# A change to a kernel

A Trainium2 kernel in Tile for eight cores. Each change is traced through the code before it is run; then its result is given, and at the end why.

## The inputs

From the reference program:

~~~python
kernel_name = 'mk_prb_d1_jaxref_r8_709e4a'
_drawn_inputs = setup_float32
def setup_float32(seed: int=0):
    np.random.seed(seed)
    _w = jnp.asarray
    def _L0_attn_setup():
        import jax, jax.numpy as jnp
        import numpy as np
        B, S, D = (4, 256, 256)
        H, HD = (16, 128)
        key = jax.random.key(0)
        ks = jax.random.split(key, 5)
        sd = 1.0 / np.sqrt(D)
        return {'hidden_states': jax.random.normal(ks[0], (B, S, D), dtype=jnp.float32), 'Wq': jax.random.uniform(ks[1], (D, H * HD), jnp.float32, -sd, sd), 'Wk': jax.random.uniform(ks[2], (D, H * HD), jnp.float32, -sd, sd), 'Wv': jax.random.uniform(ks[3], (D, H * HD), jnp.float32, -sd, sd), 'Wo': jax.random.uniform(ks[4], (H * HD, D), jnp.float32, -sd, sd)}
    _L0_attn_in = _L0_attn_setup()
    def _L0_ffn_setup():
        import jax, jax.numpy as jnp
        import numpy as np
        HID = 256
        INTER = 1024
        NEXP = 8
        TOPK = 2
        EPS = 1e-05
        def _mock_fused_moe(x, selected_experts, routing_weights, expert_weight):
            y = jnp.einsum('bsh,hd->bsd', x, expert_weight)
            scale = routing_weights.sum(axis=-1, keepdims=True)
            return y * scale
        key = jax.random.key(0)
        ks = jax.random.split(key, 6)
        s = lambda fan_in: 1.0 / np.sqrt(fan_in)
        return {'hidden_states': jax.random.normal(ks[0], (4, 512, HID), dtype=jnp.float32), 'gate_w': jax.random.uniform(ks[1], (HID, NEXP), jnp.float32, -s(HID), s(HID)), 'up_w': jax.random.uniform(ks[2], (HID, INTER), jnp.float32, -s(HID), s(HID)), 'down_w': jax.random.uniform(ks[3], (INTER, HID), jnp.float32, -s(INTER), s(INTER)), 'expert_weight': jax.random.normal(ks[4], (HID, HID), dtype=jnp.float32), 'ln_gamma': jnp.ones((HID,), jnp.float32), 'ln_beta': jnp.zeros((HID,), jnp.float32)}
    _L0_ffn_in = _L0_ffn_setup()
    _d = {'L0_attn_hidden_states': _L0_attn_in['hidden_states'], 'L0_attn_Wq': _L0_attn_in['Wq'], 'L0_attn_Wk': _L0_attn_in['Wk'], 'L0_attn_Wv': _L0_attn_in['Wv'], 'L0_attn_Wo': _L0_attn_in['Wo'], 'L0_ffn_gate_w': _L0_ffn_in['gate_w'], 'L0_ffn_up_w': _L0_ffn_in['up_w'], 'L0_ffn_down_w': _L0_ffn_in['down_w'], 'L0_ffn_expert_weight': _L0_ffn_in['expert_weight'], 'L0_ffn_ln_gamma': _L0_ffn_in['ln_gamma'], 'L0_ffn_ln_beta': _L0_ffn_in['ln_beta']}
    _x0 = _d['L0_attn_hidden_states']
    _d['L0_attn_hidden_states'] = jax.random.normal(jax.random.fold_in(jax.random.key(0), 1), (4, 1024, 256), dtype=_x0.dtype)
    del _x0
    return _d
def setup_float32(seed=0):
    import zlib
    import numpy as np
    out = dict(_drawn_inputs(seed))
    spreads = {'L0_ffn_ln_gamma': (1.0, 0.2), 'L0_ffn_ln_beta': (0.0, 0.1)}
    factors = {}
    for name, (base, spread) in spreads.items():
        noise = np.random.default_rng([zlib.crc32(name.encode()), seed]).standard_normal(out[name].shape)
        drawn = base * np.exp(spread * noise) if base else spread * noise
        out[name] = jnp.asarray(drawn.astype(out[name].dtype))
    for name, factor in factors.items():
        out[name] = (out[name] * factor).astype(out[name].dtype)
    return out
def setup_inputs():
    return {k: jnp.asarray(v).astype(jnp.bfloat16) for k, v in setup_float32(0).items()}
~~~

## The kernel

This version passes the check below.

~~~python
from contextlib import ExitStack
import concourse.bass as bass
from concourse import mybir
from concourse.libnrt import (
    PhysicalAddress,
    get_dma_mask_from_physical,
    logical_to_physical_core_id,
)
BF = mybir.dt.bfloat16
F32 = mybir.dt.float32
ACTF = mybir.ActivationFunctionType
ALU = mybir.AluOpType
POOL = mybir.EngineType.Pool
PE = mybir.EngineType.PE
S = 1024
NT = 8
D = 256
NH = 8
HD = 128
CH = 512
SCALE = HD ** -0.5
EPS = 1e-5
ALL = [list(range(8))]
def input_shard_spec():
    return {
        "L0_attn_hidden_states": (("core_a", "core_b"), None, None),
        "L0_attn_Wq": (None, "hbm"),
        "L0_attn_Wk": (None, "hbm"),
        "L0_attn_Wv": (None, "hbm"),
        "L0_attn_Wo": ("hbm", None),
    }
def rank0_phys(arm):
    lg, node = arm.logical, arm.node_id_4
    return logical_to_physical_core_id(lg % 128 - lg % 8, node & 1, trn_type="TRN2")
def send_to_rank0(tc, cc, sem, slot_ap, part):
    for arm in tc.SwitchCoreId([POOL]):
        target = rank0_phys(arm)
        pa = PhysicalAddress.from_phys(target)
        cc.remote_dma(
            slot_ap(arm.logical % 8), part, remote_sem=sem, pid=pa.pnc,
            routing_id=arm.pa.rid, dma_engine_mask=get_dma_mask_from_physical(arm.pa.phys, target),
        )
def wait_on_rank0(tc, cc, sem, recv):
    for arm in tc.SwitchCoreId([POOL]):
        if arm.logical % 8 == 0:
            target = rank0_phys(arm)
            total = 0
            for r in range(8):
                src = logical_to_physical_core_id(arm.logical % 128 + r, arm.node_id_4 & 1, trn_type="TRN2")
                total += bin(get_dma_mask_from_physical(src, target)).count("1")
            cc.wait_inc(sem, total, acquire=[recv])
def kernel(tc, ins, outs):
    nc = tc.nc
    x = ins["L0_attn_hidden_states"]
    out = outs[0]
    wq, wk, wv, wo = (ins["L0_attn_W" + c] for c in "qkvo")
    with ExitStack() as es:
        const = es.enter_context(tc.sbuf_pool(name="const", bufs=1))
        work = es.enter_context(tc.sbuf_pool(name="work", bufs=3))
        ps = es.enter_context(tc.psum_pool(name="ps", bufs=1))
        nc.scalar.preload_act_table_set("natural_log_exp_and_others")
        xt = const.tile([128, NT, D], BF, name="xt")
        def load_x(t):
            nc.sync.dma_start(out=xt[:, t:t + 2, :], in_=x[0, t * 128:(t + 2) * 128, :].rearrange("(t p) d -> p t d", p=128))
        def weight(eng, name, w, parts=1):
            t = const.tile([128, w.shape[0] // 128, w.shape[1]], BF, name=name)
            n = w.shape[1] // parts
            for i in range(parts):
                eng.dma_start(out=t[:, :, i * n:(i + 1) * n], in_=w[:, i * n:(i + 1) * n].rearrange("(k p) n -> p k n", p=128))
            return t
        load_x(0)
        load_x(2)
        wv_s = weight(nc.scalar, "wv_s", wv, 2)
        wq_s = weight(nc.sync, "wq_s", wq)
        wk_s = weight(nc.scalar, "wk_s", wk)
        load_x(4)
        load_x(6)
        pid = nc.partition_id()
        half = pid % 2
        epst = const.tile([128, 1], F32, name="epst")
        nc.vector.memset(epst[:], EPS)
        warm = const.tile([128, 512], BF, name="warm")
        nc.vector.memset(warm[:], 0.0)
        ident = const.tile([128, 128], BF, name="ident")
        nc.gpsimd.memset(ident[:], 1.0)
        nc.gpsimd.affine_select(out=ident[:], in_=ident[:], pattern=[[1, 128]], compare_op=ALU.is_equal, fill=0.0, base=0, channel_multiplier=-1)
        vaug = const.tile([128, NT, NH, 130], BF, name="vaug")
        nc.gpsimd.memset(vaug[:, :, :, 128:130], 1.0)
        resf = const.tile([128, NT, 256], BF, name="resf")
        nc.gpsimd.memset(resf[:].bitcast(F32), 0.0)
        recv0 = const.tile([128, 8, 4, 256], BF, name="recv0")
        recv1 = const.tile([128, 4, 8, 256], BF, name="recv1")
        nc.gpsimd.memset(recv0[:].bitcast(F32), 0.0)
        nc.gpsimd.memset(recv1[:].bitcast(F32), 0.0)
        cc = es.enter_context(tc.collective(replica_groups=ALL, shared_outs=[recv0[:], recv1[:]], sems=5))
        xnT = const.tile([128, 2, S], BF, name="xnT")
        xfT = const.tile([128, 2, 512], BF, name="xfT")
        qT = const.tile([128, NH, S], BF, name="qT")
        kT = const.tile([128, NH, S], BF, name="kT")
        oT = const.tile([128, NH, S], BF, name="oT")
        hT = const.tile([128, 8, 512], BF, name="hT")
        part = const.tile([128, NT, 256], BF, name="part")
        def bank(tag, dt=F32, cols=512):
            bufs = {"sp": 3, "op": 2, "pj": 2}[tag]
            return ps.tile([128, cols], dt, name=tag, tag=tag, bufs=bufs)
        tpb = ps.tile([128, 4, 256], BF, name="tpb")
        tpn = [0]
        def tslot():
            tpn[0] += 1
            return tpb[:, tpn[0] % 4, :]
        es.enter_context(tc.manual_schedule(engines={PE, POOL}))
        w_ps = bank("sp")
        for _ in range(6):
            nc.tensor.matmul(w_ps[:], lhsT=warm[:, 0:128], rhs=warm[:], start=True, stop=True)
        def rstd_of(var_ap, n, tag):
            r = work.tile([128, n], F32, name=tag)
            nc.scalar.activation(out=r[:], in_=var_ap, func=ACTF.Ln, bias=epst[:])
            nc.scalar.activation(out=r[:], in_=r[:], func=ACTF.Exp, scale=-0.5)
            return r
        def layernorm(t0, n):
            mv = work.tile([128, n, 2], F32, name=f"mv{n}")
            for i in range(n):
                st = work.tile([128, 6], F32, name="st")
                nc.vector.bn_stats(out=st[:], in_=xt[:, t0 + i, :])
                nc.vector.bn_aggr(out=mv[:, i, :], in_=st[:])
            r = rstd_of(mv[:, :, 1], n, f"rs{n}")
            xns = []
            for i in range(n):
                xn = work.tile([128, D], BF, name="xn", bufs=8)
                nc.vector.tensor_scalar(out=xn[:], in0=xt[:, t0 + i, :], scalar1=mv[:, i, 0:1], scalar2=r[:, i:i + 1], op0=ALU.subtract, op1=ALU.mult)
                xns.append(xn)
            return xns
        def ln_tr(t, xn):
            pt = tslot()
            for k in range(2):
                nc.tensor.transpose(pt[:, k * 128:(k + 1) * 128], xn[:, k * 128:(k + 1) * 128], ident[:])
            nc.vector.tensor_copy(out=xnT[:, :, t * 128:(t + 1) * 128], in_=pt.rearrange("p (k q) -> p k q", k=2))
        def proj_qk(w_s, dst, h, c, eng):
            p = bank("pj")
            for k in range(2):
                nc.tensor.matmul(p[:], lhsT=w_s[:, k, h * 128:(h + 1) * 128], rhs=xnT[:, k, c * CH:(c + 1) * CH], start=k == 0, stop=k == 1)
            eng(out=dst[:, h, c * CH:(c + 1) * CH], in_=p[:])
        def proj_v(t, g, eng=None):
            p = bank("pj")
            for k in range(2):
                nc.tensor.matmul(p[:], lhsT=xnT[:, k, t * 128:(t + 1) * 128], rhs=wv_s[:, k, g * 512:(g + 1) * 512], start=k == 0, stop=k == 1)
            (eng or nc.scalar.copy)(out=vaug[:, t, g * 4:(g + 1) * 4, 0:128], in_=p[:].rearrange("p (h d) -> p h d", h=4))
        def score_groups(c):
            d = 4 * c
            return [[(j, 0)] for j in range(d)] + [[(d, 0)], [(d + 1, 1), (d + 3, 3)], [(d + 2, 2)]]
        def scores(h, c, g, blocks):
            sp = bank("sp")
            pt = work.tile([128, CH], BF, name="pt", tag="pt", bufs=16)
            o = 0
            for (j, q0) in g:
                w = CH - q0 * 128
                nc.tensor.matmul(sp[:, o:o + w], lhsT=kT[:, h, j * 128:(j + 1) * 128], rhs=qT[:, h, c * CH + q0 * 128:(c + 1) * CH], start=True, stop=True)
                for q in range(q0, 4):
                    blocks[j, q] = pt[:, o + (q - q0) * 128:o + (q - q0 + 1) * 128]
                o += w
            nc.scalar.activation(out=pt[:, 0:o], in_=sp[:, 0:o], func=ACTF.Exp, scale=SCALE)
            for (j, q0) in g:
                if j >= 4 * c:
                    b = blocks[j, q0]
                    nc.gpsimd.affine_select(out=b, in_=b, pattern=[[1, 128]], compare_op=ALU.is_ge, fill=0.0, base=0, channel_multiplier=-1)
        opt = {}
        def pv(h, c, q, blocks):
            if q % 2 == 0:
                opt[h, c] = bank("op")
            op = opt[h, c][:].rearrange("p (i n) -> p i n", i=2)
            for j in range(4 * c + q + 1):
                nc.tensor.matmul(op[:, q % 2, 0:129], lhsT=blocks[j, q], rhs=vaug[:, j, h, 0:129], start=j == 0, stop=j == 4 * c + q)
            if q % 2 == 0:
                return
            rl = work.tile([128, 2], F32, name="rl")
            nc.vector.reciprocal(out=rl[:], in_=op[:, :, 128])
            ob = work.tile([128, 2, 128], BF, name="ob", bufs=4)
            nc.vector.tensor_tensor(out=ob[:], in0=op[:, :, 0:128], in1=rl[:].unsqueeze(2).broadcast_to([128, 2, 128]), op=ALU.mult)
            def tr():
                tp = tslot()
                for i in range(2):
                    nc.tensor.transpose(tp[:, i * 128:(i + 1) * 128], ob[:, i, :], ident[:])
                q0 = (4 * c + q - 1) * 128
                nc.vector.tensor_copy(out=oT[:, h, q0:q0 + 256], in_=tp)
            late.append([2, tr])
        def ffn_in(c):
            nc.vector.tensor_copy(out=xfT[:, :, c * 256:(c + 1) * 256], in_=xnT[:, :, bass.ds(c * 512 + half * 256, 256)])
        def ffn_up(c, m0):
            cs = slice(c * 256, (c + 1) * 256)
            p = bank("pj")
            for i in range(2):
                m = m0 + i
                for k in range(2):
                    nc.tensor.matmul(p[:, i * 256:(i + 1) * 256], lhsT=up_s[:, k, m * 128:(m + 1) * 128], rhs=xfT[:, k, cs], start=k == 0, stop=k == 1)
            r = work.tile([128, 512], BF, name="relu")
            nc.scalar.activation(out=r[:], in_=p[:], func=ACTF.Relu)
            r3 = r[:].rearrange("p (i n) -> p i n", i=2)
            nc.vector.tensor_tensor(out=hT[:, m0:m0 + 2, cs], in0=r3, in1=r3, op=ALU.mult)
        moes = {}
        def ffn_moe(t):
            p = bank("pj")
            for k in range(2):
                nc.tensor.matmul(p[:, 0:264], lhsT=xfT[:, k, t * 128:(t + 1) * 128], rhs=eg_s[:, k, :], start=k == 0, stop=k == 1)
            top = work.tile([128, 8], F32, name="top")
            nc.vector.max(out=top[:], in_=p[:, 256:264])
            sc = work.tile([128, 1], F32, name="sc")
            nc.vector.tensor_tensor(out=sc[:], in0=top[:, 0:1], in1=top[:, 1:2], op=ALU.add)
            moes[t] = work.tile([128, 256], F32, name="moe", bufs=4)
            nc.scalar.activation(out=moes[t][:], in_=p[:, 0:256], func=ACTF.Copy, scale=sc[:])
        def ffn_down(t):
            p = bank("pj")
            for m in range(8):
                nc.tensor.matmul(p[:, 0:256], lhsT=hT[:, m, t * 128:(t + 1) * 128], rhs=dn_s[:, m, :], start=m == 0, stop=m == 7)
            y = work.tile([128, 256], F32, name="y")
            nc.vector.tensor_tensor(out=y[:], in0=p[:, 0:256], in1=moes[t][:], op=ALU.add)
            st = work.tile([128, 6], F32, name="st2")
            mv = work.tile([128, 2], F32, name="mv2")
            nc.vector.bn_stats(out=st[:], in_=y[:])
            nc.vector.bn_aggr(out=mv[:], in_=st[:])
            r = rstd_of(mv[:, 1:2], 1, "rs1")
            nc.vector.tensor_scalar(out=y[:], in0=y[:], scalar1=mv[:, 0:1], scalar2=r[:], op0=ALU.subtract, op1=ALU.mult)
            nc.gpsimd.tensor_tensor(out=y[:], in0=y[:], in1=gam[:], op=ALU.mult)
            nc.gpsimd.tensor_tensor(out=y[:], in0=y[:], in1=bet[:], op=ALU.add)
            nc.vector.tensor_tensor(out=resf[:, bass.ds((t // 2) * 4 + half * 2 + t % 2, 1), :], in0=y[:].unsqueeze(1), in1=xf[:, t:t + 1, :], op=ALU.add)
        wop = {}
        def wo_tile(t, hs, tag="pj"):
            if 0 in hs:
                wop[t] = bank(tag)
            for h in hs:
                nc.tensor.matmul(wop[t][:, 0:256], lhsT=oT[:, h, t * 128:(t + 1) * 128], rhs=wo_s[:, h, :], start=h == 0, stop=h == NH - 1)
            if NH - 1 in hs:
                nc.vector.tensor_tensor(out=part[:, t, :], in0=wop[t][:, 0:256], in1=resf[:, t, :], op=ALU.add)
        def out_tiles(t0, n, eng):
            for t in range(t0, t0 + n):
                o = work.tile([128, 4, 256], BF, name="fin", bufs=4)
                r = recv0[:, :, t, :] if t < 4 else recv1[:, t - 4, :, :]
                r = r.rearrange("p (b s) d -> p b s d", s=2)
                eng.tensor_tensor(out=o[:], in0=r[:, :, 0, :], in1=r[:, :, 1, :], op=ALU.add)
                nc.sync.dma_start(out=out[:, t * 128:(t + 1) * 128, :].rearrange("b p d -> p b d"), in_=o[:])
        late = []
        def run(atom):
            atom()
            for e in late:
                e[0] -= 1
            while late and late[0][0] < 0:
                late.pop(0)[1]()
        def flush():
            while late:
                late.pop(0)[1]()
        def mix(ss, os):
            done = 0
            for i, s in enumerate(ss):
                run(s)
                upto = (i + 1) * len(os) // len(ss)
                for o in os[done:upto]:
                    run(o)
                done = upto
        vcopy, acopy = nc.vector.tensor_copy, nc.scalar.copy
        P = lambda f, *a: (lambda: f(*a))
        xn = layernorm(0, 2)
        ln_tr(0, xn[0])
        ln_tr(1, xn[1])
        xn += layernorm(2, 2)
        proj_v(0, 0)
        proj_v(0, 1)
        ln_tr(2, xn[2])
        proj_v(1, 0)
        proj_v(1, 1)
        ln_tr(3, xn[3])
        eg_s = const.tile([128, 2, 264], BF, name="eg_s")
        nc.sync.dma_start(out=eg_s[:, :, 0:256], in_=ins["L0_ffn_expert_weight"][:, :].rearrange("(k p) n -> p k n", p=128))
        nc.sync.dma_start(out=eg_s[:, :, 256:264], in_=ins["L0_ffn_gate_w"][:, :].rearrange("(k p) n -> p k n", p=128))
        up_s = weight(nc.sync, "up_s", ins["L0_ffn_up_w"])
        dn_s = weight(nc.sync, "dn_s", ins["L0_ffn_down_w"])
        gam = const.tile([128, 256], BF, name="gam")
        bet = const.tile([128, 256], BF, name="bet")
        nc.sync.dma_start(out=gam[:], in_=ins["L0_ffn_ln_gamma"][:].partition_broadcast(128))
        nc.sync.dma_start(out=bet[:], in_=ins["L0_ffn_ln_beta"][:].partition_broadcast(128))
        wo_s = weight(nc.sync, "wo_s", wo)
        xf = const.tile([128, 4, D], BF, name="xf")
        for c in range(2):
            nc.sync.dma_start(
                out=xf[:, 2 * c:2 * c + 2, :],
                in_=x[0, bass.ds(c * 512 + half * 256, 256), :].rearrange("(t p) d -> p t d", p=128),
            )
        proj_v(2, 0)
        proj_v(2, 1)
        proj_qk(wq_s, qT, 0, 0, vcopy)
        proj_qk(wk_s, kT, 0, 0, acopy)
        xn += layernorm(4, 4)
        proj_v(3, 0)
        proj_v(3, 1)
        prev = None
        fill = [P(ln_tr, 4, xn[4]), P(ln_tr, 5, xn[5]), P(ln_tr, 6, xn[6]), P(ln_tr, 7, xn[7])]
        ffn_in(0)
        f2 = [P(ffn_up, 0, 0), P(ffn_up, 0, 2), P(ffn_up, 0, 4), P(ffn_up, 0, 6), P(ffn_moe, 0), P(ffn_moe, 1), P(ffn_down, 0), P(ffn_down, 1)]
        f3 = [P(proj_v, t, g) for t in range(4, 8) for g in range(2)]
        fill += [a for ab in zip(f3, f2) for a in ab]
        per = -(-len(fill) // NH)
        for h in range(NH):
            blocks = {}
            ss = [P(scores, h, 0, g, blocks) for g in score_groups(0)]
            nh, ncn = (h + 1, 0) if h + 1 < NH else (0, 1)
            os = [P(proj_qk, wq_s, qT, nh, ncn, vcopy), P(proj_qk, wk_s, kT, nh, ncn, acopy)]
            os += fill[h * per:(h + 1) * per]
            if prev is not None:
                os += [P(pv, h - 1, 0, q, prev) for q in range(4)]
            mix(ss, os)
            prev = blocks
        ffn_in(1)
        fills = {
            2: [P(wo_tile, t, range(NH)) for t in range(0, 2)],
            3: [P(wo_tile, t, range(NH)) for t in range(2, 4)] + [lambda: send_to_rank0(tc, cc, cc.sems[0], lambda r: recv0[:, r, :, :], part[:, 0:4, :])],
            4: [P(ffn_up, 1, 0), P(ffn_up, 1, 2)],
            5: [P(ffn_up, 1, 4), P(ffn_up, 1, 6)],
            6: [P(ffn_moe, 2), P(ffn_moe, 3), P(ffn_down, 2), P(ffn_down, 3)],
            7: [lambda: wait_on_rank0(tc, cc, cc.sems[0], recv0[:]), lambda: out_tiles(0, 4, nc.gpsimd)],
        }
        pc = (NH - 1, 0)
        for h in range(NH):
            blocks = {}
            ss = [P(scores, h, 1, g, blocks) for g in score_groups(1)]
            os = []
            if h + 1 < NH:
                os += [P(proj_qk, wq_s, qT, h + 1, 1, vcopy), P(proj_qk, wk_s, kT, h + 1, 1, vcopy)]
            os += fills.get(h, [])
            os += [P(pv, pc[0], pc[1], q, prev) for q in range(4)]
            mix(ss, os)
            prev, pc = blocks, (h, 1)
        L = range(NH - 1)
        run(P(wo_tile, 4, L, "pj"))
        pv(NH - 1, 1, 0, prev)
        pv(NH - 1, 1, 1, prev)
        run(P(wo_tile, 5, L, "pj"))
        pv(NH - 1, 1, 2, prev)
        pv(NH - 1, 1, 3, prev)
        run(P(wo_tile, 6, L, "sp"))
        run(P(wo_tile, 7, L, "sp"))
        flush()
        for t in range(4, 8):
            wo_tile(t, [NH - 1])
        for t in range(4, 8):
            send_to_rank0(tc, cc, cc.sems[t - 3], lambda r: recv1[:, t - 4, r, :], part[:, t, :])
        for t in range(4, 8):
            wait_on_rank0(tc, cc, cc.sems[t - 3], recv1[:, t - 4, :, :])
            out_tiles(t, 1, nc.vector)
~~~

## The check

Each version is built for the chip and then run in the instruction-level simulator with its race detector on. The run must end, and the outputs must be finite and agree with the reference within bounds. A version can fail by a data race, a semaphore race, a deadlock, NaN or inf, wrong values, a read of memory that it has not written, or a refusal by the build. The simulator fills memory that was never written with NaN and refuses most reads of bytes that still belong to an earlier tile. Tile gives a tile its slot at its first write; tiles of one tag take their slots in the order in which the code first writes them, while other ready work may be reordered; a deadlock over slots is found when the kernel is built.

## Change 1, to the kernel above

~~~diff
--- before.py
+++ after.py
@@ -12,6 +12,7 @@
 ALU = mybir.AluOpType
 POOL = mybir.EngineType.Pool
 PE = mybir.EngineType.PE
+DVE = mybir.EngineType.DVE
 S = 1024
 NT = 8
 D = 256
@@ -68,13 +69,11 @@
             for i in range(parts):
                 eng.dma_start(out=t[:, :, i * n:(i + 1) * n], in_=w[:, i * n:(i + 1) * n].rearrange("(k p) n -> p k n", p=128))
             return t
-        load_x(0)
-        load_x(2)
+        for t in range(0, NT, 2):
+            load_x(t)
         wv_s = weight(nc.scalar, "wv_s", wv, 2)
         wq_s = weight(nc.sync, "wq_s", wq)
         wk_s = weight(nc.scalar, "wk_s", wk)
-        load_x(4)
-        load_x(6)
         pid = nc.partition_id()
         half = pid % 2
         epst = const.tile([128, 1], F32, name="epst")
@@ -108,7 +107,8 @@
         def tslot():
             tpn[0] += 1
             return tpb[:, tpn[0] % 4, :]
-        es.enter_context(tc.manual_schedule(engines={PE, POOL}))
+        prelude = tc.manual_schedule(engines={PE, POOL, DVE})
+        prelude.__enter__()
         w_ps = bank("sp")
         for _ in range(6):
             nc.tensor.matmul(w_ps[:], lhsT=warm[:, 0:128], rhs=warm[:], start=True, stop=True)
@@ -182,7 +182,7 @@
                     nc.tensor.transpose(tp[:, i * 128:(i + 1) * 128], ob[:, i, :], ident[:])
                 q0 = (4 * c + q - 1) * 128
                 nc.vector.tensor_copy(out=oT[:, h, q0:q0 + 256], in_=tp)
-            late.append([2, tr])
+            late.append([3, tr])
         def ffn_in(c):
             nc.vector.tensor_copy(out=xfT[:, :, c * 256:(c + 1) * 256], in_=xnT[:, :, bass.ds(c * 512 + half * 256, 256)])
         def ffn_up(c, m0):
@@ -257,7 +257,8 @@
                 done = upto
         vcopy, acopy = nc.vector.tensor_copy, nc.scalar.copy
         P = lambda f, *a: (lambda: f(*a))
-        xn = layernorm(0, 2)
+        xn = layernorm(0, 1)
+        xn += layernorm(1, 1)
         ln_tr(0, xn[0])
         ln_tr(1, xn[1])
         xn += layernorm(2, 2)
@@ -287,9 +288,12 @@
         proj_v(2, 1)
         proj_qk(wq_s, qT, 0, 0, vcopy)
         proj_qk(wk_s, kT, 0, 0, acopy)
-        xn += layernorm(4, 4)
+        xn += layernorm(4, 2)
         proj_v(3, 0)
         proj_v(3, 1)
+        xn += layernorm(6, 2)
+        prelude.__exit__(None, None, None)
+        es.enter_context(tc.manual_schedule(engines={PE, POOL}))
         prev = None
         fill = [P(ln_tr, 4, xn[4]), P(ln_tr, 5, xn[5]), P(ln_tr, 6, xn[6]), P(ln_tr, 7, xn[7])]
         ffn_in(0)
@@ -314,7 +318,7 @@
             4: [P(ffn_up, 1, 0), P(ffn_up, 1, 2)],
             5: [P(ffn_up, 1, 4), P(ffn_up, 1, 6)],
             6: [P(ffn_moe, 2), P(ffn_moe, 3), P(ffn_down, 2), P(ffn_down, 3)],
-            7: [lambda: wait_on_rank0(tc, cc, cc.sems[0], recv0[:]), lambda: out_tiles(0, 4, nc.gpsimd)],
+            7: [lambda: wait_on_rank0(tc, cc, cc.sems[0], recv0[:]), lambda: out_tiles(0, 4, nc.vector)],
         }
         pc = (NH - 1, 0)
         for h in range(NH):
@@ -328,14 +332,10 @@
             mix(ss, os)
             prev, pc = blocks, (h, 1)
         L = range(NH - 1)
-        run(P(wo_tile, 4, L, "pj"))
-        pv(NH - 1, 1, 0, prev)
-        pv(NH - 1, 1, 1, prev)
-        run(P(wo_tile, 5, L, "pj"))
-        pv(NH - 1, 1, 2, prev)
-        pv(NH - 1, 1, 3, prev)
-        run(P(wo_tile, 6, L, "sp"))
-        run(P(wo_tile, 7, L, "sp"))
+        for q in range(4):
+            run(P(pv, NH - 1, 1, q, prev))
+        for t, tag in ((4, "pj"), (5, "pj"), (6, "sp"), (7, "sp")):
+            run(P(wo_tile, t, L, tag))
         flush()
         for t in range(4, 8):
             wo_tile(t, [NH - 1])
~~~

### Trace

1. The hunks, in order.
 - A name `DVE = mybir.EngineType.DVE`.
 - The four `load_x` calls now stand together ahead of `wv_s`, `wq_s` and `wk_s`; they write `xt`.
 - `manual_schedule` becomes a `prelude` scope over PE, POOL and DVE, entered by hand.
 - `late.append([2, tr])` becomes 3: the delay before the `oT` transposes; touches `ob` (bufs 4), `tpb`, `oT`.
 - `layernorm(0, 2)` splits into two of n=1: tags `mv1`, `rs1`.
 - `layernorm(4, 4)` splits into (4,2) and (6,2): tags `mv2`, `rs2`; then the prelude exits and a PE/POOL scope is entered.
 - `out_tiles(0, 4, ...)` moves from `nc.gpsimd` to `nc.vector`: `recv0`, tag `fin`.
 - Tail: four `pv` of head 7 as `run` atoms first, then `wo_tile` 4 to 7 with tags pj, pj, sp, sp.

2. Loads. `for t in range(0, NT, 2)` gives t = 0, 2, 4, 6, each writing `xt[:, t:t + 2, :]`, so all 8 row tiles are written as before. `wq_s` sits behind them on the sync queue; its readers depend on its own DMA. This is a timing change only.

3. Split layernorms. With n=1, `mv` is [128,1,2], `mv[:, :, 1]` is [128,1], and `r` is [128,1]; `scalar1=mv[:, 0, 0:1]` and `scalar2=r[:, 0:1]` are per-partition scalars of the same dtype (here F32), as the Trainium skill's VectorE page demands of two pointer scalars. List lengths: 1, 2, 4, 6, 8. `xn[4]`..`xn[7]` exist before `fill = [P(ln_tr, 4, xn[4]), ...` evaluates them. The values per row are those of the unsplit call.

4. Do the tags collide? `rs1` is [128,1] F32 here and also in `ffn_down`: same shape. `mv2` is [128,2,2] here and [128,2] in `ffn_down`, sharing slots sized to the larger. Uses of `mv2` in the prelude: three, in three buffers; the first `ffn_down` use takes a slot whose readers (two `tensor_scalar` and one Ln) came earlier in the code. `xn` is written 8 times into `bufs=8`, so no write waits for `ln_tr` of tiles 4 to 7. No slot cycle arises.

5. Can the fixed DVE order in the prelude lock? DVE order: stats and scale of tile 0, of tile 1, copies for `ln_tr` 0 and 1, stats and scale of 2 and 3, copies 2 and 3, the `vcopy` of `proj_qk`, stats of 4 and 5, then of 6 and 7. Each waits on something earlier in the text: `ln_tr(0)`'s copy on PE transposes of `xn[0]`; the q copy on two matmuls that need `wq_s` and `xnT` columns 0 to 511, written by copies 0 to 3. PE follows the text too: `proj_v(0,0)` needs only copy 0. The pj tag has two banks: `proj_v(3,0)`'s bank is freed by `vcopy` on DVE, which is before `layernorm(4, 2)`. ACT is not held, and its work (Ln, Exp, copies) depends only on earlier lines. A cycle would need a backward dependency, and none exists.

6. The scope change. `prelude.__exit__(None, None, None)` precedes the new `es.enter_context(...)` with no instruction between. Might PE instructions of the two scopes mix? How the builder joins them is not printed. Data dependencies and slot order by tag cover pj, sp, `tpb` and `xnT`, so correctness does not rest on the join. POOL has no instruction inside the prelude.

7. The delay of 3. `run` calls the atom, then decrements every entry, the new one included. An entry made at atom n reads 2 afterwards, then 1, 0, -1, and fires after atom n+3 (before: n+2). First loop, h≥1: `per` = ceil(20/8) = 3, nine `os` against three `ss`, so the order ends s2, pv1, pv2, pv3. Entry A from pv1: 2, 1, 0, and -1 after the next head's s0. Entry B from pv3: 2, then 1 after s0, 0 and -1 after the two projections. At most two `ob` are pending against four buffers.

8. Does `tr` still come before readers of `oT` in the text? Second loop h=0: six `os`, seven `ss`, `pv(7,0,3)` last. Its entry fires in h=1, after three atoms. The first `wo_tile(0, range(NH))` belongs to h=2, so all eight heads of columns 0 to 511 are written by then. This closes for tiles 0 to 3.

9. The tail needs the tightest count. h=7: `os` = wait, out, pv0..pv3 for head 6; `upto` = 0,1,2,3,4,5,6. Sequence: s0, s1, wait, s2, out, s3, pv0, s4, pv1 (A=2), s5 (1), pv2 (0), s6 (-1, A fires), pv3 (B=2). So head 6's tiles 4 and 5 are written within h=7. Tail: pv(7,0): B=1; pv(7,1): B=0, new C=2; pv(7,2): B=-1 fires, writing head 6's tiles 6 and 7; C=1; pv(7,3): C=0, new E=2; `wo_tile` 4 with L=0..6: its reads of heads 0 to 6 are all written; C fires afterwards. `wo_tile` 5, E=0; `wo_tile` 6, E fires; `wo_tile` 7; `flush()` finds nothing. Then `wo_tile(t, [NH - 1])` reads head 7, all written by C and E. Order is right.

10. PSUM in the tail. Tiles 4 and 5 hold both pj banks and 6 and 7 two of three sp banks until head 7's matmul with `stop`. Between them only `tr` runs, in `tpb`. `tpb` is 4×256×2 = 2048 bytes, one bank by itself, so transposes clearing has_written bits there touch no open group, the zero region being one bank per the Trainium skill's PSUM page. The op bank: q=0's group finishes before q=1's `start`, which clears bits, not data. Banks total 3+2+2+1 = 8, unchanged. The pt tiles: 7 per head, two heads 14 of 16; the tail adds none.

11. `out_tiles` on DVE. Writer of `recv0`: memset on POOL, then remote writes; the wait is `cc.wait_inc(sem, total, acquire=[recv])` on POOL with `recv0[:]`. Formerly the add sat on POOL behind the wait in the held order; does DVE get an edge? `acquire` names the bytes, and the last lines already pair the same call with `out_tiles(t, 1, nc.vector)` on `recv1`, so the DVE read depends on the acquire rather than on queue order. The operand legality: two SBUF inputs over all 128 partitions, same start quadrant, BF16, output `fin` [128,4,256]; `fin` has four buffers and eight uses, freed by the sync DMAs.

12. Does a DVE stalled on rank 0 lock anything? The wait needs the eight sends of h=3. Rank 0's own send needs `part[:, 0:4, :]`, DVE adds which the wait follows through POOL order, hence scheduled ahead of the `out_tiles` adds. Other ranks' sends depend on their own engines. Rank 0's later PE work may stall behind DVE but nothing remote needs it for `sems[0]`. No cycle.

13. Weighing. The riskiest new access is the DVE read of `recv0`, closed by `acquire=[recv]`; next is the tail's read of `oT` head 6, closed by B firing at pv(7,2). The remaining doubt is the unprinted behaviour of leaving and re-entering `manual_schedule`. The forecast is a pass.

Verdict before the run: it passes the check (chance of passing: 87 in 100).

### Result

The version passed the check.

## Why change 1 passed

A near version read memory that it had not written, or went out of bounds:

~~~text
concourse.bass_interp.WorkerFailure: Worker process crashed during simulation: 5 (exit code 1), 7 (exit code 1), 8 (exit code 1)
Worker 5 raised RuntimeError: Attempt to read data for sbuf tensor oT_145 (id: 21) accessed memory that's uninitialized
(The other workers' errors are in this exception's `raised`, and on stderr.)
~~~

From that version to this one:

~~~diff
--- before.py
+++ after.py
@@ -333,12 +333,8 @@
             prev, pc = blocks, (h, 1)
         L = range(NH - 1)
-        run(P(wo_tile, 4, L, "pj"))
-        pv(NH - 1, 1, 0, prev)
-        pv(NH - 1, 1, 1, prev)
-        run(P(wo_tile, 5, L, "pj"))
-        pv(NH - 1, 1, 2, prev)
-        pv(NH - 1, 1, 3, prev)
-        run(P(wo_tile, 6, L, "sp"))
-        run(P(wo_tile, 7, L, "sp"))
+        for q in range(4):
+            run(P(pv, NH - 1, 1, q, prev))
+        for t, tag in ((4, "pj"), (5, "pj"), (6, "sp"), (7, "sp")):
+            run(P(wo_tile, t, L, tag))
         flush()
         for t in range(4, 8):
~~~

The tightest place is head 6's `oT` columns 768 to 1023, produced by the delayed `tr` of `pv(6, 1, 3)`. That entry reads 2 when the head loop ends. In this version each tail `pv` is an atom under `run`, so it falls to 1, 0 and -1 and fires after `pv(7,1,2)`. That is before `wo_tile` 6 reads heads 0 to 6 of columns 768 to 895. The line that keeps it right is `run(P(pv, NH - 1, 1, q, prev))`.

The near version differs only in the tail and so has `late.append([3, tr])` too. Its `pv` calls are plain, not counted by `run`. Only `wo_tile` 4 and 5 count: the entry goes 2, 1, 0, and `wo_tile` 6 is traced before the copy. The message names `oT_145` as uninitialized and does not name the reader; by these counts `wo_tile` 6 is the only reader traced ahead of its write.

With the first kernel's delay of 2 the same old tail held: the entry left the loop at 1, and `wo_tile` 5 brought it to -1, ahead of `wo_tile` 6. The rule comes from the code (`e[0] -= 1`, fire below zero): a write traced after its reader does not feed it.

On a chip. No chip run of this version is shown, and a pass in the simulator leaves that open.

The trace in hindsight. Step 9 decided it, and its counts hold. Step 7's "h≥1 ... nine `os`" is false: h=6 has eight and h=7 has six, since `fill` holds 20; two pending `ob` is still the most. On step 12's "which the wait follows through POOL order": `cc.wait_inc` by default executes nothing and holds no engine; this core's later accesses of `recv0` wait. The same holds where step 11 puts the wait on POOL; its conclusion that the DVE read depends on the acquire is right. Step 6 leaves open how the builder joins the two scopes, which is not printed; the pass settles that the scope switch builds and runs here.

To carry over. When a delay counted in atoms is lengthened, recount for every later reader, at loop ends and in tails, how many counted atoms precede it, leaving out calls that bypass the counter.
